# A change to a kernel

A Trainium2 kernel in raw Bass. Each change is traced through the code before it is run; then its result is given, and at the end why.

## The inputs

The reference program's inputs, by name, type and shape:

~~~text
L0_attn_x: float32 [2, 2048, 256]
L0_attn_Wq: float32 [256, 256]
L0_attn_bq: float32 [256]
L0_attn_Wk: float32 [256, 256]
L0_attn_bk: float32 [256]
L0_attn_Wv: float32 [256, 256]
L0_attn_bv: float32 [256]
L0_attn_Wo: float32 [256, 256]
L0_attn_bo: float32 [256]
L0_ffn_wqkv: float32 [2, 256, 1536]
L0_ffn_q_scale: float32 [2, 64]
L0_ffn_k_scale: float32 [2, 64]
L0_ffn_wo: float32 [2, 512, 256]
L0_ffn_ln_g: float32 [2, 256]
L0_ffn_ln_b: float32 [2, 256]
L0_ffn_w1: float32 [2, 256, 1364]
L0_ffn_b1: float32 [2, 1364]
L0_ffn_w2: float32 [2, 682, 256]
L0_ffn_b2: float32 [2, 256]
~~~

## The kernel

This version passes the check below. Parts that the changes do not touch are left out, as marked.

~~~python
from contextlib import ExitStack
import concourse.bass as bass
import numpy as np
from concourse import mybir
F32 = mybir.dt.float32
BF16 = mybir.dt.bfloat16
F32R = mybir.dt.float32r
ACT = mybir.ActivationFunctionType
ALU = mybir.AluOpType
AX = mybir.AxisListType
P = 128
B, T, C = 2, 2048, 256
NT = B * T // P
TB = T // P
# ... lines 15 to 18 left out
def identities(nc, block, ident, identb, made):
    @block.gpsimd
    def _(pool):
        nc.gpsimd.memset(ident[:], 0.0).then_inc(made, 1)
        pool.wait_ge(made, 1)
        nc.gpsimd.affine_select(out=ident[:], in_=ident[:], compare_op=ALU.not_equal, fill=1.0,
                                base=0, pattern=[[-1, P]], channel_multiplier=1).then_inc(made, 1)
        pool.wait_ge(made, 2)
        nc.gpsimd.tensor_copy(identb[:], ident[:]).then_inc(made, 1)
UNROLL = 4
class Step:
    def __init__(self, t, skipped, turn, tiles):
        self.t, self.skipped, self.turn = t, skipped, turn
        self.tiles = tiles
    def exists(self, d):
        return 0 <= self.t + self.skipped + d < self.tiles
    def layer(self, d):
        return (self.t + self.skipped + d) // NT
    def first(self, d):
        return self.turn is None and (self.t + self.skipped + d) % NT < 2
    def position(self, d):
        v = (self.t + self.skipped + d) % NT // 2
        return v if self.turn is None else v + UNROLL // 2 * self.turn
    def tile(self, d):
# ... lines 43 to 48 stand in the diff
    def on(self, sem, per_step, when=lambda step: True):
        self.sems[sem.name] = (sem, per_step, when)
        self.fallen[sem.name] = 0
        return sem
    def upto(self, sem, count):
        self.eng.wait_ge(sem, count - self.fallen[sem.name])
    def fall(self, steps):
        for sem, per_step, when in self.sems.values():
# ... lines 57 to 60 left out
def walk(waiter, segments, tiles):
    t, skipped = segments[0][0], 0
    for first, steps, turns in segments:
# ... lines 64 to 75 left out
GROUP = 4
QKV_LEAD = 4
def project_phase(nc, ins, x_sb, V1, qk_dram, ident, identb):
    with ExitStack() as ctx:
        sb = lambda n, s, d=F32: ctx.enter_context(nc.sbuf_tensor(n, s, d))
        ps = lambda n, s, d=F32: ctx.enter_context(nc.psum_tensor(n, s, d))
        sem = nc.alloc_semaphore
        HD = D1 // 2
# ... lines 84 to 88 left out
        cos_sb = sb("cos1_sb", [P, TB, HD])
        sin_sb = sb("sin1_sb", [P, TB, 2, HD])
# ... lines 91 to 94 left out
        minus_half = sb("minus_half0", [P, 1])
# ... lines 96 to 98 left out
        qk = sb("qk0", [P, 2, 2 * C])
        qk_cos = sb("qk_cos", [P, 2, 2 * C])
        qk_sin = sb("qk_sin", [P, 2, 2 * C])
        qk_rot = sb("qk_rot0", [P, 2, 2 * C])
# ... lines 103 to 112 left out
        stats_made, mv_made, var_made, rstd_made, nmr_made = (sem(f"{n}0_made") for n in ("stats", "mv", "var", "rstd", "nmr"))
        xn_made, xT_in_psum, xT_rounded, xT_split = sem("xn0_made"), sem("xT0_in_psum"), sem("xT0_rounded"), sem("xT0_split")
        proj_done, qk_copied, v_copied = sem("proj0_done"), sem("qk0_copied"), sem("v0_copied")
# ... lines 116 to 123 left out
        exists = lambda v: 0 <= v < NT
# ... lines 125 to 127 left out
        def _(sp):
# ... lines 129 to 131 left out
            for g in range(NT // GROUP):
                b, tokens = g * GROUP // TB, slice(g * GROUP % TB * P, (g * GROUP % TB + GROUP) * P)
                sp.wait_ge(qkT_split, GROUP * (g + 1))
                for part, tile in enumerate((hiT, loT)):
                    for c in range(4):
                        heads = slice(b * H1 + c % 2 * (H1 // 2), b * H1 + (c % 2 + 1) * (H1 // 2))
                        rows = qk_dram[c // 2, part, heads].rearrange("h d t -> (h d) t")
# ... lines 139 to 142 left out
        def _(dve):
            for t in steps:
# ... lines 145 to 178 left out
                if exists(t - 2):
                    v = t - 2
                    g, at = v // GROUP, v % GROUP
# ... lines 182 to 243 left out
        def _(act):
# ... lines 245 to 248 left out
            for t in steps:
                if exists(t + 1):
                    s = (t + 1) % 2
                    act.wait_ge(xT_in_psum, t + 2)
                    nc.scalar.copy(xT_hi[:, s], psT[:, s, 0:C]).then_inc(xT_rounded, 1)
                if exists(t + 2):
                    s = (t + 2) % 4
                    act.wait_ge(nmr_made, t + 3)
                    nc.scalar.activation(xn[:, s], x_sb[:, t + 2, :], ACT.Identity, bias=nmr[:, s:s + 1], scale=rstd[:, s:s + 1]).then_inc(xn_made, 1)
                if t == -2:
                    act.wait_ge(weights_loaded, 16)
                    nc.scalar.copy(w_hi[:], w_sb[:]).then_inc(w_rounded, 1)
                    act.wait_ge(bias_loaded, 16)
                    nc.scalar.copy(bias_hi[:], bias_sb[:]).then_inc(w_rounded, 1)
                if exists(t):
# ... lines 264 to 267 left out
                    nc.scalar.copy(qk[:, s], psQK[:, s]).then_inc(qk_copied, 1)
                    nc.scalar.copy(V1[:, b * H1:(b + 1) * H1, t % TB, :], psV[:, s, 0:C].rearrange("p (h d) -> p h d", h=H1)).then_inc(v_copied, 1)
                if exists(t - 2):
                    v = t - 2
                    g, at = v // GROUP, v % GROUP
# ... lines 273 to 275 left out
                    nc.scalar.copy(hiT[:, g % 2, :, at * P:(at + 1) * P], psR[:, v % 2].rearrange("p (c t) -> p c t", c=4)).then_inc(qkT_rounded, 1)
SPLIT_ROWS = 3 * D1
SCORE_ROWS = SPLIT_ROWS + 2
SECOND = P // 2
BLOCKS = T // 512
BANKS1 = 3
UNITS = 2
PROBS = 8
# ... lines 284 to 289 left out
def mask_and_shift(nc, pool, mask_sb, shift_sb):
    mask_made, shift_made = nc.alloc_semaphore("mask_made"), nc.alloc_semaphore("shift_made")
    nc.gpsimd.memset(shift_sb[:], 0.0).then_inc(shift_made, 1)
    pool.wait_ge(shift_made, 1)
    nc.gpsimd.affine_select(out=shift_sb[:, 0], in_=shift_sb[:, 0], compare_op=ALU.not_equal, fill=1.0,
                            base=1, pattern=[[-1, P]], channel_multiplier=1)
    nc.gpsimd.affine_select(out=shift_sb[:, 1], in_=shift_sb[:, 1], compare_op=ALU.not_equal, fill=1.0,
# ... lines 297 to 306 stand in the diff
        ps = lambda n, s, d=F32: ctx.enter_context(nc.psum_tensor(n, s, d))
        sem = nc.alloc_semaphore
        q_stack = sb("q_stack", [P, BODY, T], F32R)
        k_stack = sb("k_stack", [P, BODY, T], F32R)
        v_ones = sb("v_ones", [P, BODY, TB, VW])
        probs = sb("probs", [P, PROBS, 512])
# ... lines 313 to 322 left out
        for_max_loaded, for_scores_loaded, rows_loaded = ([sem(f"{name}_loaded{slot}") for slot in range(BODY)] for name in ("for_max", "for_scores", "rows"))
# ... lines 324 to 413 left out
        def _(pe):
# ... lines 415 to 423 left out
            def score_for_max(r, tile, block_of_keys, begun=None):
# ... lines 425 to 428 left out
                rows = slice(SECOND, SECOND + SPLIT_ROWS)
# ... lines 430 to 442 left out
            def score(r, s, j):
                item = BLOCKS * (TB * r + s) + j
# ... lines 445 to 468 left out
            def step(r, d, s, left, first=False):
# ... lines 470 to 499 left out
        def _(act):
# ... lines 501 to 510 left out
            def head(r, n, left):
                for d, s in steps():
# ... lines 513 to 515 left out
                    for j in range(BLOCKS):
                        if (d, s, j) == (0, ROWS_STEP, 3) and left >= 1:
                            place = [what[3] for what in aux_items(left)].index("rows")
# ... lines 519 to 527 left out
        def _(dve):
# ... lines 529 to 540 left out
            def write_output(r, n, unit):
                next_item()
                item = aux[:, unit, 0].rearrange("p (c j d) -> p c j d", c=4, j=4)
# ... lines 544 to 566 left out
def output_phase(nc, ins, x_sb, QO, ident, x1_dram, load_weights):
    with ExitStack() as ctx:
        sb = lambda n, s, d=F32: ctx.enter_context(nc.sbuf_tensor(n, s, d))
        ps = lambda n, s, d=F32: ctx.enter_context(nc.psum_tensor(n, s, d))
        sem = nc.alloc_semaphore
# ... lines 572 to 580 left out
        minus_half = sb("minus_half2", [P, 1])
# ... lines 582 to 588 left out
        stats_made, mv_made, var_made, rstd_made, nmr_made = ([sem(f"{x}2{j}_made") for j in range(2)] for x in ("stats", "mv", "var", "rstd", "nmr"))
# ... lines 590 to 635 left out
        def _(act):
# ... lines 637 to 640 left out
            for st in walk(w, OUT_SEGMENTS, NT):
# ... lines 642 to 644 left out
                if st.exists(2):
                    b = (st.t + 2) % 2
                    nc.scalar.copy(o_tile[:, st.slot(2)].rearrange("p (h d) -> p h d", d=D1),
                                   QO[:, b * H1:(b + 1) * H1, st.position(2), :]).then_inc(o_made, 1)
# ... lines 649 to 655 left out
        def _(dve):
# ... lines 657 to 659 left out
            def minus_mean_rstd(j, v, s):
                w.upto(rstd_made[j], v + 1)
                nc.vector.scalar_tensor_tensor(nmr[:, j, s:s + 1], mv[:, j, s, 0:1], -1.0, rstd[:, j, s:s + 1], ALU.mult, ALU.mult).then_inc(nmr_made[j], 1)
            def statistics(j, v, s, src):
                nc.vector.bn_stats(stats[:, j, s, :], src).then_inc(stats_made[j], 1)
# ... lines 665 to 667 left out
            for st in walk(w, OUT_SEGMENTS, NT):
# ... lines 669 to 672 left out
                if st.exists(-3):
                    w.upto(y_normed_made, t - 2)
                    x1_tile = x1_sb[:, (t - 3) % 2, st.position(-3), :]
                    nc.vector.tensor_tensor(x1_tile, y_normed[:, st.slot(-3)], x_sb[:, st.tile(-3), :], ALU.add).then_inc(x1_written, 1)
# ... lines 677 to 686 left out
LAYERS = 2
SPLIT_STEPS = (-2, -1)
H2, D2 = 8, 64
INNER = H2 * D2
HID = 682
HW = HID // P
HR = P // 2
# ... lines 694 to 701 stand in the diff
         + [(f"PT{j}", 0, "act" if j % 2 == 0 else "dve", 4 + j) for j in range(4)]
         + [("q", 2, "act", 0), ("k", 2, "act", 1), ("v", 2, "act", 2), ("hT", -1, "act", 3), ("oT", 0, "act", 0)]
         + [(f"H{j}", -1, "act", 1 + j) for j in range(3)]
         + [(f"S{j}", 1, "dve", 4 + j) for j in range(4)]
# ... lines 706 to 708 left out
BANK_OF = {name: b for name, _, _, b in ITEMS}
# ... lines 710 to 712 left out
SEGMENTS = ((-2, 5, 0), (3, UNROLL, 6), (27, 8, 0), (35, UNROLL, 6), (59, 8, 0))
# ... lines 714 to 716 left out
    before = sum((turns - 1) * steps for first, steps, turns in SEGMENTS if turns and first < NT)
    return step.t + before + d - (LAYERS - 1) * NT
def item_counts():
    ready, freed, n = {}, {}, {"ready": {"act": 0, "dve": 0}, "freed": {"act": 0, "dve": 0}}
    t, skipped = SEGMENTS[0][0], 0
    for first, steps, turns in SEGMENTS:
        for _ in range(steps):
            step = Step(t, skipped, None, LAYERS * NT)
# ... lines 725 to 736 left out
class Weights:
    def __init__(self, nc, ctx):
        sb = lambda n, s, d=F32: ctx.enter_context(nc.sbuf_tensor(n, s, d))
        sem = nc.alloc_semaphore
# ... lines 741 to 755 left out
    def x1_places(self, free_space):
        places, at = [], 0
# ... lines 758 to 778 left out
def feed_forward_phase(nc, weights, x_sb, free_space, x1_dram, x1_places, mask_sb, shift_sb, ident, identb):
    with ExitStack() as ctx:
        sb = lambda n, s, d=F32: ctx.enter_context(nc.sbuf_tensor(n, s, d))
        sem = nc.alloc_semaphore
        wqkv_sb, wo_sb, w1_sb, w2_sb = weights.wqkv, weights.wo, weights.w1, weights.w2
        qks_sb, cos_sb, sin_sb, b2_sb = weights.qk_scale, weights.cos, weights.sin, weights.b2
# ... lines 785 to 795 left out
        in_free = buffers_in(free_space)
        after_split = [buffers_in(wqkv_sb[:, l].rearrange("p k n -> p (k n)")) for l in range(LAYERS)]
        zero_col = sb("zero_col", [P, 1])
        minus_half = sb("minus_half3", [P, 2 * H2])
# ... lines 800 to 802 left out
        wqkv_hi = sb("wqkv3_hi", [P, LAYERS, NC, 3 * INNER], F32R)
        wqkv_lo = sb("wqkv3_lo", [P, LAYERS, NC, 3 * INNER], F32R)
        squares = in_free(2, INNER)
        qk = in_free(2, INNER)
# ... lines 807 to 817 stand in the diff
        sums = sb("sums3", [P, 4, 2])
        rsums = sb("rsums3", [P, 4, 2])
        PT = after_split[1](4, 2, 2, P)
        oT = after_split[0](4, P)
        x_mid = in_free(4, C)
# ... lines 823 to 835 left out
        ps = [ctx.enter_context(nc.psum_tensor(f"bank{b}", [P, 512], F32)) for b in range(BANKS)]
        bank = lambda name: ps[BANK_OF[name]]
        for_act, for_dve = sem("items_for_act"), sem("items_for_dve")
        by_act, by_dve = sem("read_by_act"), sem("read_by_dve")
        ready_sem, freed_sem = {"act": for_act, "dve": for_dve}, {"act": by_act, "dve": by_dve}
        loaded_pe, loaded_act, loaded_dve, loaded_pool = weights.loaded_pe, weights.loaded_act, weights.loaded_dve, weights.loaded_pool
# ... lines 842 to 847 stand in the diff
        gate_made, x_b2_made, norm2_floor, var_made = sem("gate_made"), sem("x_b2_made"), sem("norm2_floor_made"), sem("var3_made")
        wqkv_rounded, wqkv_split, xT_rounded = sem("wqkv_rounded"), sem("wqkv_split"), sem("xT_rounded")
        fstats_made, fmv_made, fvar_made, frstd_made, fnmr_made = (sem(f"{x}_made") for x in ("fstats", "fmv", "fvar", "frstd", "fnmr"))
        first_layer_done, last_x_written = sem("first_layer_done"), sem("last_x_written")
        ready, freed = item_counts()
        block = ctx.enter_context(nc.Block())
        @block.sync
        def _(sp):
            sp.wait_ge(first_layer_done, 1)
            for tiles, place, loaded in x1_places[:-1]:
                sp.dma_start(place, x1_dram[:, tiles]).then_inc(loaded, 16)
        @block.gpsimd
# ... lines 860 to 872 stand in the diff
                    w.upto(hmv_made, t)
                    nc.gpsimd.tensor_scalar(var_eps[:], mv[:, 1:2], EPS, None, ALU.add).then_inc(var_made, 1)
                    w.upto(var_made, t)
                    nc.gpsimd.tensor_tensor(out=rstd[:], in0=var_eps[:], in1=minus_half[:, 0:1], op=ALU.pow).then_inc(hrstd_made, 1)
                    nc.gpsimd.tensor_tensor(out=x_sb[:, st.tile(-1), :], in0=x_mid[:, st.slot(-1)], in1=b2_sb[:, st.layer(-1)], op=ALU.add).then_inc(x_b2_made, 1)
                if last_layer(-2)(st):
                    n = nth_last(st, -2)
                    w.upto(fmv_made, n + 1)
                    nc.gpsimd.tensor_scalar(fvar_eps[:], fmv[:, st.slot(-2), 1:2], EPS, None, ALU.add).then_inc(fvar_made, 1)
                    w.upto(fvar_made, n + 1)
                    nc.gpsimd.tensor_tensor(out=frstd[:, st.slot(-2)], in0=fvar_eps[:], in1=minus_half[:, 0:1], op=ALU.pow).then_inc(frstd_made, 1)
# ... lines 884 to 899 stand in the diff
            w.on(by_act, len(FREES["act"])), w.on(by_dve, len(FREES["dve"]))
            w.on(x_staged, 1), w.on(rotary_done, 1)
            last_in_bank = {}
            pe.wait_ge(loaded_pe[0], 16 * 4)
            def read(name, v):
                w.upto(freed_sem[FREED_BY[name]], freed[name, v])
            def begin(name, v):
                before = last_in_bank.get(BANK_OF[name])
                if before:
                    read(*before)
                last_in_bank[BANK_OF[name]] = (name, v)
                return bank(name)
            def end(instruction, name):
                instruction.then_inc(ready_sem[READY_FOR[name]], 1)
            for st in walk(w, SEGMENTS, LAYERS * NT):
# ... lines 915 to 930 left out
                if st.exists(-1):
                    read("Y", t - 1)
                    out = begin("shift", t - 1)
                    last = nc.tensor.matmul(out[:, 0:P], shift_sb[:, 0], x_mid[:, st.slot(-1), P:C], start=True, stop=st.first(-1))
                    if not st.first(-1):
                        last = nc.tensor.matmul(out[:, 0:P], shift_sb[:, 1], x_mid[:, st.slot(-3), P:C], start=False, stop=True)
                    end(last, "shift")
                if st.exists(0):
                    for j in range(4):
# ... lines 940 to 946 stand in the diff
                    if st.turn is None and t == SPLIT_STEPS[1] + 1:
                        pe.wait_ge(wqkv_split, 6)
                    read("xT", t + 2)
                    L = st.layer(2)
                    for a, name in enumerate(("q", "k", "v")):
# ... lines 952 to 959 left out
                if st.exists(-1):
                    read("shift", t - 1)
                    out = begin("hT", t - 1)
                    for k in range(NC):
                        last = nc.tensor.transpose(out[:, k * P:(k + 1) * P], hn[:, k * P:(k + 1) * P], ident[:])
                    end(last, "hT")
                if st.exists(0):
# ... lines 967 to 979 stand in the diff
                    for j in range(3):
                        out = begin(f"H{j}", t - 1)
                        for i, chunk in enumerate((2 * j, 2 * j + 1, HW + 2 * j, HW + 2 * j + 1) if j < 2 else (HW - 1, 2 * HW, 2 * HW - 1)):
                            for k in range(NC):
                                last = nc.tensor.matmul(out[:, i * P:(i + 1) * P], w1_sb[:, st.layer(-1), k, chunk * P:(chunk + 1) * P], hT[:, k],
                                                        start=(k == 0), stop=(k == NC - 1))
                        end(last, f"H{j}")
# ... lines 987 to 1001 stand in the diff
                    for c in range(4):
                        last = nc.tensor.matmul(out[:, 0:C], oT[:, c], wo_sb[:, st.layer(0), c], start=(c == 0), stop=(c == 3))
                    end(last, "Y")
                if st.exists(-1):
# ... lines 1006 to 1008 left out
                    for c in range(HC):
                        rows = slice(0, P if c < HW else HR)
# ... lines 1011 to 1013 left out
        def _(act):
# ... lines 1015 to 1019 left out
            def item(name, v):
                w.upto(for_act, ready[name, v])
                return bank(name)
            def round_wqkv(layer):
                act.wait_ge(loaded_pe[layer], 16 * 4)
                for a in range(3):
                    columns = slice(a * INNER, (a + 1) * INNER)
                    nc.scalar.copy(wqkv_hi[:, layer, :, columns], wqkv_sb[:, layer, :, columns]).then_inc(wqkv_rounded, 1)
            for st in walk(w, SEGMENTS, LAYERS * NT):
# ... lines 1029 to 1031 left out
                if st.exists(2):
                    src = item("xT", t + 2)
                    s = st.slot(2, 2)
                    nc.scalar.copy(xT_hi[:, s, P:P + 1], zero_col[:] if st.first(2) else carry_hi[:, st.slot(0)])
                    nc.scalar.copy(xT_hi[:, s, 0:P], src[:, 0:P])
                    nc.scalar.copy(carry_hi[:, st.slot(2)], src[:, C - 1:C])
                    nc.scalar.copy(xT_hi[:, s, P + 1:], src[:, P:C - 1]).then_inc(xT_rounded, 1)
                if st.exists(1):
# ... lines 1040 to 1054 stand in the diff
                    for k in range(NC):
                        last = nc.scalar.activation(hT[:, k], src[:, k * P:(k + 1) * P], ACT.Identity,
                                                    bias=lnb_sb[:, st.layer(-1), k:k + 1], scale=lng_sb[:, st.layer(-1), k:k + 1])
                    last.then_inc(by_act, 1)
                if st.exists(0):
                    src = item("oT", t)
                    nc.scalar.copy(oT[:].rearrange("p c t -> p (c t)"), src[:]).then_inc(by_act, 1)
                if st.exists(2):
                    src = item("v", t + 2)
                    nc.scalar.copy(v_sb[:, st.slot(2)], src[:]).then_inc(by_act, 1)
# ... lines 1065 to 1070 left out
                if st.exists(-1):
                    for j in range(3):
                        src = item(f"H{j}", t - 1)
                        for i in range(2):
                            chunk = 2 * j + i
                            if chunk < HW:
                                last = nc.scalar.activation(gate[:, chunk], src[:, (2 + i) * P:(3 + i) * P], ACT.Gelu,
                                                            bias=b1_sb[:, st.layer(-1), HW + chunk:HW + chunk + 1])
                            else:
                                last = nc.scalar.activation(gate[0:HR, chunk], src[HR:P, P:2 * P], ACT.Gelu, bias=b1_sb[HR:P, st.layer(-1), 2 * HW:])
                        last.then_inc(gate_made, 1)
# ... lines 1082 to 1091 stand in the diff
        def _(dve):
            w = Waiter(dve)
            w.on(for_dve, sum(r == "dve" for r in READY_FOR.values()))
            for s_, n in ((squares_made, 2), (sin_rnorm_made, 3), (gate_made, 3), (hrstd_made, 1), (x_b2_made, 1),
# ... lines 1096 to 1105 stand in the diff
                return bank(name)
            def split_wqkv(layer):
                for a in range(3):
                    dve.wait_ge(wqkv_rounded, 3 * layer + a + 1)
                    columns = slice(a * INNER, (a + 1) * INNER)
                    nc.vector.tensor_tensor(wqkv_lo[:, layer, :, columns], wqkv_sb[:, layer, :, columns],
                                            wqkv_hi[:, layer, :, columns], ALU.subtract).then_inc(wqkv_split, 1)
            def hidden(st, j):
                t = st.t
                w.upto(gate_made, 3 * (t - 1) + j + 1)
                for i in range(2):
                    chunk = 2 * j + i
                    rows, column = (slice(0, P), chunk) if chunk < HW else (slice(0, HR), 2 * HW)
                    last = nc.vector.scalar_tensor_tensor(act_T[rows, chunk], bank(f"H{j}")[rows, i * P:(i + 1) * P],
                                                          b1_dve[rows, st.layer(-1), column:column + 1], gate[rows, chunk], ALU.add, ALU.mult)
                last.then_inc(by_dve, 1)
            for st in walk(w, SEGMENTS, LAYERS * NT):
# ... lines 1123 to 1125 left out
                if st.exists(2):
                    w.upto(xT_rounded, t + 3)
                    src, s = item("xT", t + 2), st.slot(2, 2)
# ... lines 1129 to 1131 left out
                    nc.vector.tensor_tensor(xT_lo[:, s, P + 1:], src[:, P:C - 1], xT_hi[:, s, P + 1:], ALU.subtract).then_inc(by_dve, 1)
                if st.exists(-1):
# ... lines 1134 to 1137 left out
                    nc.vector.bn_stats(stats[:, 1], up[:, 0:P]).then_inc(hstats_made, 1)
                    w.upto(hstats_made, t)
                    nc.vector.bn_aggr(mv[:], stats[:]).then_inc(hmv_made, 1)
                if last_layer(-2)(st):
                    if not st.exists(-1):
                        dve.drain().then_inc(last_x_written, 1)
                        dve.wait_ge(last_x_written, 1)
                    nc.vector.bn_stats(fstats[:, st.slot(-2)], x_sb[:, st.tile(-2), :]).then_inc(fstats_made, 1)
                if last_layer(-3)(st):
                    w.upto(frstd_made, nth_last(st, -3) + 1)
                    nc.vector.scalar_tensor_tensor(fnmr[:, st.slot(-3)], fmv[:, st.slot(-3), 0:1], -1.0, frstd[:, st.slot(-3)], ALU.mult, ALU.mult).then_inc(fnmr_made, 1)
                if last_layer(-2)(st):
# ... lines 1150 to 1179 stand in the diff
                if t == SPLIT_STEPS[1] and st.turn is None:
# ... lines 1181 to 1200 stand in the diff
                if st.exists(-1):
                    src = item("F", t - 1)
                    w.upto(x_b2_made, t)
                    nc.vector.tensor_tensor(x_sb[:, st.tile(-1), :], src[:, 0:C], x_sb[:, st.tile(-1), :], ALU.add).then_inc(by_dve, 1)
def final_phase(nc, x_sb, x1_dram, x1_places, out):
    sem = nc.alloc_semaphore
    sum_made_dve, sum_made_pool, out_stored = sem("sum_made_dve"), sem("sum_made_pool"), sem("out_stored")
    out_tiles = out.rearrange("b (t p) c -> p (b t) c", p=P)
    STEP = 3
    pieces = []
    for n, (tiles, place, loaded) in enumerate(x1_places):
        for at in range(tiles.start, tiles.stop, STEP):
            end = min(at + STEP, tiles.stop)
            pieces.append((slice(at, end), place[:, at - tiles.start:end - tiles.start], loaded, n in (1, 2)))
    by_dve, by_pool = ([p for p in pieces if p[3] == late] for late in (False, True))
    with ExitStack() as ctx:
        block = ctx.enter_context(nc.Block())
        @block.sync
        def _(sp):
            tiles, place, loaded = x1_places[-1]
            sp.dma_start(place, x1_dram[:, tiles]).then_inc(loaded, 16)
# ... lines 1222 to 1229 left out
        def _(pool):
            for here, place, loaded, _ in by_pool:
                pool.wait_ge(loaded, 16)
                nc.gpsimd.tensor_tensor(out=x_sb[:, here], in0=x_sb[:, here], in1=place, op=ALU.add).then_inc(sum_made_pool, 1)
        @block.vector
        def _(dve):
            for here, place, loaded, _ in by_dve:
                dve.wait_ge(loaded, 16)
                nc.vector.tensor_tensor(x_sb[:, here], x_sb[:, here], place, ALU.add).then_inc(sum_made_dve, 1)
def program(nc, ins, out):
    with ExitStack() as ctx:
        hold = lambda c, n, s, d=F32: c.enter_context(nc.sbuf_tensor(n, s, d))
# ... lines 1242 to 1248 stand in the diff
        rows_dram = nc.dram_tensor("rows_dram", (NH, 2, T), F32).ap()
        with ExitStack() as till_fed:
            QO = hold(till_fed, "QO", [P, NH, TB, D1])
            with ExitStack() as heads:
                V1 = hold(heads, "V1", [P, NH, TB, D1])
# ... lines 1254 to 1261 left out
def kernel(**inputs):
# ... lines 1263 to 1270 left out
    half = np.arange(0, D2, 2, dtype=f32)
    inv2 = (f32(1.0) / f32(10000.0) ** (half / f32(D2))).astype(f32)
    fr2 = pos[:, None] * inv2[None, :]
    base = (half + f32(0.4 * D2)) / f32(1.4 * D2)
    power = (pos - f32(T // 2)) / f32(P // 2)
    scale = (base[None, :] ** power[:, None]).astype(f32)
# ... lines 1277 to 1314 left out
~~~

## The check

Each version is built for the chip and then run in the instruction-level simulator with its race detector on. The run must end, and the outputs must be finite and agree with the reference within bounds. A version can fail by a data race, a semaphore race, a deadlock, NaN or inf, wrong values, a read of memory that it has not written, or a refusal by the build. The simulator fills memory that was never written with NaN and refuses most reads of bytes that still belong to an earlier tile. The race detector takes semaphore waits and drains, with what follows from them, as order. Queue order serves between TensorE's matmuls and transposes, except in the row-tile case below; on another engine it does not order a compute instruction's write after an earlier compute instruction's read, whatever the distance. It also counts as data races, when nothing orders them, two engines on one PSUM bank and 32-partition quadrant, reads included; two matmuls from different row tiles of one tiling mode into one bank and quadrant; and two Pool instructions in which different Q7 cores both read or both write the same 16 partitions, the cores being counted from each operand's start partition. A wait on an engine's compute instruction covers its earlier compute instructions. Most reads of SBUF or PSUM bytes last written under another tensor's name are refused, padding included.

## Change 1, to the kernel above

~~~diff
--- before.py
+++ after.py
@@ -43,6 +43,16 @@
         return (self.t + self.skipped + d) % 2 * TB + self.position(d)
     def slot(self, d, n=4):
         return (self.t + d) % n
+    def current(self, d):
+        return self.slot(d) // 2
+    def key_blocks(self, d):
+        return (self.current(d),) if self.first(d) else (0, 1)
+    def tile_of_pair(self, d):
+        return (self.t + self.skipped + d) % 2
+    def table(self, d):
+        return (self.t + self.skipped + d) // 2 % 2
+    def pair(self, d):
+        return (self.t + d) // 2
 class Waiter:
     def __init__(self, eng):
         self.eng, self.sems, self.fallen = eng, {}, {}
@@ -297,10 +307,11 @@
                             base=-(P - 1), pattern=[[-1, P]], channel_multiplier=1)
     nc.gpsimd.memset(mask_sb[:], 0.0).then_inc(mask_made, 1)
     pool.wait_ge(mask_made, 1)
-    nc.gpsimd.affine_select(out=mask_sb[:, :, 0:P], in_=mask_sb[:, :, 0:P], compare_op=ALU.is_ge, fill=NO_KEY,
-                            base=0, pattern=[[0, 2], [1, P]], channel_multiplier=-1)
-    nc.gpsimd.affine_select(out=mask_sb[:, :, P:], in_=mask_sb[:, :, P:], compare_op=ALU.is_ge, fill=NO_KEY,
-                            base=0, pattern=[[0, 2], [-1, P]], channel_multiplier=1)
+    for keys in (slice(0, P), slice(2 * P, 3 * P)):
+        nc.gpsimd.affine_select(out=mask_sb[:, keys], in_=mask_sb[:, keys], compare_op=ALU.is_ge, fill=NO_KEY,
+                                base=0, pattern=[[1, P]], channel_multiplier=-1)
+    nc.gpsimd.affine_select(out=mask_sb[:, P:2 * P], in_=mask_sb[:, P:2 * P], compare_op=ALU.is_ge, fill=NO_KEY,
+                            base=0, pattern=[[-1, P]], channel_multiplier=1)
 def attention_phase(nc, qk_dram, rows_dram, QO, V1, mask_sb, shift_sb, ident):
     with ExitStack() as ctx:
         sb = lambda n, s, d=F32: ctx.enter_context(nc.sbuf_tensor(n, s, d))
@@ -694,8 +705,8 @@
 HC = HW + 1
 assert HID % P <= HR
 W1_CHUNKS = 2 * HW + 1
-NO_KEY = -1e30
-PAIRS = ((0, 2), (4, 6), (1, 3), (5, 7))
+NO_KEY, NO_SCORE = 1e30, 3e38
+PAIRS = ((0, 2), (1, 3), (4, 6), (5, 7))
 PLACE = {h: (j, u) for j, pair in enumerate(PAIRS) for u, h in enumerate(pair)}
 BANKS = 8
 ITEMS = ([("xT", 2, "act", 0), ("qT", 1, "act", 1), ("kT", 1, "act", 2), ("shift", -1, "dve", 3)]
@@ -807,11 +818,14 @@
         qk_cos = in_free(2, INNER)
         qk_sin = in_free(2, INNER)
         qk_rot = squares
+        qks_swapped = in_free(LAYERS, 2, D2)
+        cos_table = sb("cos_table", [P, 2, 2, D2])
+        sin_table = sb("sin_table", [P, 2, 2, D2])
         norm2 = sb("norm2", [P, 2 * H2])
         norm2_min = sb("norm2_min", [P, 2 * H2])
-        rnorm = sb("rnorm", [P, 2 * H2])
+        rnorm = sb("rnorm", [P, 2, 2 * H2])
         qT = after_split[0](4, P)
-        kT = sb("kT3", [P, 4, 4, P])
+        kT = sb("kT3", [P, 2, 2, 4, P])
         v_sb = in_free(4, INNER)
         probs = after_split[0](4, 2, 2 * P)
         negmax = sb("negmax3", [P, 4, 2])
@@ -842,6 +856,7 @@
         zero_made, half_made, qscale_made = (sem(f"{x}3_made") for x in ("zero", "half", "qscale"))
         x_staged, rotary_done = sem("x_staged"), sem("rotary_done")
         squares_made, norm2_made, sin_rnorm_made = sem("squares_made"), sem("norm2_made"), sem("sin_rnorm_made")
+        qk_copied, scales_made, cos_table_made, sin_table_made = (sem(n) for n in ("qk3_copied", "scales_made", "cos_table_made", "sin_table_made"))
         cos_made, rot_made = sem("cos3_made"), sem("rot3_made")
         max_made, exps_made, rsums_made = sem("max3_made"), sem("exps3_made"), sem("rsums3_made")
         hstats_made, hmv_made, hrstd_made = sem("hstats_made"), sem("hmv_made"), sem("hrstd_made")
@@ -860,13 +875,21 @@
         def _(pool):
             w = Waiter(pool)
             w.on(norm2_made, 1), w.on(hmv_made, 1)
-            w.on(norm2_floor, 1), w.on(var_made, 1)
+            w.on(norm2_floor, 1), w.on(var_made, 1), w.on(qk_copied, 2)
+            w.on(sin_table_made, 1, lambda step: step.exists(2) and step.tile_of_pair(2) == 0)
             w.on(fmv_made, 1, last_layer(-2)), w.on(fvar_made, 1, last_layer(-2))
             nc.gpsimd.memset(minus_half[:], -0.5).then_inc(half_made, 1)
             nc.gpsimd.memset(zero_col[:], 0.0).then_inc(zero_made, 1)
             pool.wait_ge(half_made, 1)
             nc.gpsimd.tensor_copy(x_stage[:, 0], x_sb[:, 0, :]).then_inc(x_staged, 1)
             pool.wait_ge(loaded_pool, 16 * 2)
+            def rotary_tables(place, layer, position):
+                by_half = lambda a: a.rearrange("p a (s d) -> p a s d", s=2)
+                for table, source, scales, made in ((cos_table, cos_sb, qks_sb, cos_table_made), (sin_table, sin_sb, qks_swapped, sin_table_made)):
+                    nc.gpsimd.tensor_tensor(out=by_half(table[:, place]), in0=source[:, position].unsqueeze(2).to_broadcast([P, 2, 2, D2 // 2]),
+                                            in1=by_half(scales[:, layer]), op=ALU.mult).then_inc(made, 1)
+            pool.wait_ge(scales_made, 2)
+            rotary_tables(0, 0, 0)
             for st in walk(w, SEGMENTS, LAYERS * NT):
                 t = st.t
                 if st.exists(-1):
@@ -884,16 +907,21 @@
                 if st.exists(3):
                     nc.gpsimd.tensor_copy(x_stage[:, st.slot(3, 2)], x_sb[:, st.tile(3), :]).then_inc(x_staged, 1)
                 if st.exists(2):
-                    w.upto(norm2_made, t + 3)
+                    if st.tile_of_pair(2) == 0:
+                        w.upto(sin_table_made, st.pair(2) + 1)
+                    w.upto(qk_copied, 2 * (t + 3))
                     q4 = qk[:].rearrange("p a (h d) -> p a h d", d=D2)
                     o4 = qk_sin[:].rearrange("p a (h d) -> p a h d", d=D2)
                     for lo, hi in ((0, D2 // 2), (D2 // 2, 0)):
                         nc.gpsimd.tensor_tensor(out=o4[:, :, :, lo:lo + D2 // 2], in0=q4[:, :, :, hi:hi + D2 // 2],
-                                                in1=sin_sb[:, st.position(2)].unsqueeze(2).to_broadcast([P, 2, H2, D2 // 2]),
+                                                in1=sin_table[:, st.table(2), :, lo:lo + D2 // 2].unsqueeze(2).to_broadcast([P, 2, H2, D2 // 2]),
                                                 op=ALU.mult).then_inc(sin_rnorm_made, 1)
+                    w.upto(norm2_made, t + 3)
                     nc.gpsimd.tensor_scalar(norm2_min[:], norm2[:], 1e-24, None, ALU.max).then_inc(norm2_floor, 1)
                     w.upto(norm2_floor, t + 3)
-                    nc.gpsimd.tensor_tensor(out=rnorm[:], in0=norm2_min[:], in1=minus_half[:], op=ALU.pow).then_inc(sin_rnorm_made, 1)
+                    nc.gpsimd.tensor_tensor(out=rnorm[:, st.slot(2, 2)], in0=norm2_min[:], in1=minus_half[:], op=ALU.pow).then_inc(sin_rnorm_made, 1)
+                if st.exists(3) and st.tile_of_pair(3) == 0:
+                    rotary_tables(st.table(3), st.layer(3), st.position(3))
         @block.tensor
         def _(pe):
             w = Waiter(pe)
@@ -940,7 +968,7 @@
                         read(f"S{j}", t)
                         out = begin(f"PT{j}", t)
                         for u in range(2):
-                            for kb in range(1 if st.first(0) else 0, 2):
+                            for kb in st.key_blocks(0):
                                 last = nc.tensor.transpose(out[:, (2 * u + kb) * P:(2 * u + kb + 1) * P], probs[:, j, u, kb * P:(kb + 1) * P], ident[:])
                         end(last, f"PT{j}")
                 if st.exists(2):
@@ -967,13 +995,14 @@
                     for j in range(4):
                         read(f"PT{j}", t)
                     out = begin("oT", t)
+                    blocks = st.key_blocks(0)
                     for c in range(4):
-                        for kb in range(1 if st.first(0) else 0, 2):
+                        for kb in blocks:
                             for half in range(2):
                                 j, u = PLACE[2 * c + half]
                                 last = nc.tensor.matmul(out[half * D2:(half + 1) * D2, c * P:(c + 1) * P],
-                                                        v_sb[:, st.slot(0 if kb else -2), (2 * c + half) * D2:(2 * c + half + 1) * D2], PT[:, j, u, kb],
-                                                        start=(kb == 0 or st.first(0)), stop=(kb == 1), tile_position=(0, half * D2))
+                                                        v_sb[:, st.slot(0) % 2 + 2 * kb, (2 * c + half) * D2:(2 * c + half + 1) * D2], PT[:, j, u, kb],
+                                                        start=(kb == blocks[0]), stop=(kb == blocks[-1]), tile_position=(0, half * D2))
                     end(last, "oT")
                 if st.exists(-1):
                     read("hT", t - 1)
@@ -987,15 +1016,19 @@
                 if st.exists(1):
                     read("qT", t + 1)
                     read("kT", t + 1)
-                    for j in range(4):
-                        out = begin(f"S{j}", t + 1)
-                        nc.tensor.matmul(out[:], identb[:], mask_sb[:].rearrange("p a k -> p (a k)"), start=True, stop=False, skip_group_check=True)
-                        for u, h in enumerate(PAIRS[j]):
-                            rows = slice(h % 2 * D2, (h % 2 + 1) * D2)
-                            for kb in range(1 if st.first(1) else 0, 2):
-                                last = nc.tensor.matmul(out[:, (2 * u + kb) * P:(2 * u + kb + 1) * P], qT[rows, h // 2, :],
-                                                        kT[rows, st.slot(1 if kb else -1), h // 2, :], start=False, stop=(u == 1 and kb == 1), skip_group_check=True)
-                        end(last, f"S{j}")
+                    blocks = st.key_blocks(1)
+                    n_keys = P * len(blocks)
+                    for both in ((0, 1), (2, 3)):
+                        outs = [begin(f"S{j}", t + 1) for j in both]
+                        for u in range(2):
+                            for j, out in zip(both, outs):
+                                h = PAIRS[j][u]
+                                rows = slice(h % 2 * D2, (h % 2 + 1) * D2)
+                                at = 2 * u * P + blocks[0] * P
+                                last = nc.tensor.matmul(out[:, at:at + n_keys].rearrange("p (b k) -> p b k", k=P), qT[rows, h // 2, :],
+                                                        kT[rows, st.slot(1) % 2, blocks[0]:blocks[-1] + 1, h // 2, :], start=True, stop=True)
+                                if u == 1:
+                                    end(last, f"S{j}")
                 if st.exists(0):
                     read("oT", t)
                     out = begin("Y", t)
@@ -1040,15 +1073,16 @@
                     src = item("qT", t + 1)
                     nc.scalar.copy(qT[:].rearrange("p c t -> p (c t)"), src[:]).then_inc(by_act, 1)
                     src = item("kT", t + 1)
-                    nc.scalar.copy(kT[:, st.slot(1)].rearrange("p c t -> p (c t)"), src[:]).then_inc(by_act, 1)
+                    nc.scalar.copy(kT[:, st.slot(1) % 2, st.current(1)].rearrange("p c t -> p (c t)"), src[:]).then_inc(by_act, 1)
                 if st.exists(0):
+                    blocks = slice(st.key_blocks(0)[0], st.key_blocks(0)[-1] + 1)
                     for j in (0, 2):
                         src = item(f"PT{j}", t).rearrange("p (u b q) -> p u b q", u=2, b=2)
-                        b0 = 1 if st.first(0) else 0
-                        nc.scalar.copy(PT[:, j, :, b0:], src[:, :, b0:]).then_inc(by_act, 1)
+                        nc.scalar.copy(PT[:, j, :, blocks], src[:, :, blocks]).then_inc(by_act, 1)
                 if st.exists(2):
                     for a, name in enumerate(("q", "k")):
                         src = item(name, t + 2)
+                        nc.scalar.copy(qk[:, a], src[:]).then_inc(qk_copied, 1)
                         nc.scalar.activation(squares[:, a], src[:], ACT.Square).then_inc(squares_made, 1)
                 if st.exists(-1):
                     src = item("hT", t - 1)
@@ -1082,10 +1116,9 @@
                 if st.exists(1):
                     for j in range(4):
                         w.upto(max_made, 4 * (t + 1) + j + 1)
-                        src = bank(f"S{j}")
-                        b0 = P if st.first(1) else 0
-                        for u, h in enumerate(PAIRS[j]):
-                            last = nc.scalar.activation(probs[:, j, u, b0:], src[:, u * 2 * P + b0:(u + 1) * 2 * P], ACT.Exp,
+                        keys = slice(st.key_blocks(1)[0] * P, (st.key_blocks(1)[-1] + 1) * P)
+                        for u in range(2):
+                            last = nc.scalar.activation(probs[:, j, u, keys], probs[:, j, u, keys], ACT.Exp, scale=-1.0,
                                                         bias=negmax[:, j, u:u + 1], accum_out=sums[:, j, u:u + 1])
                         last.then_inc(exps_made, 1)
         @block.vector
@@ -1096,10 +1129,13 @@
                           (hstats_made, 1), (cos_made, 1), (rot_made, 1), (exps_made, 4), (rsums_made, 4), (xT_rounded, 1)):
                 w.on(s_, n)
             w.on(fstats_made, 1, last_layer(-2)), w.on(frstd_made, 1, last_layer(-3))
+            w.on(cos_table_made, 1, lambda step: step.exists(2) and step.tile_of_pair(2) == 0)
             dve.wait_ge(loaded_dve, 48)
             for l in range(LAYERS):
-                nc.vector.tensor_scalar(qks_sb[:, l, 0], qks_sb[:, l, 0], 8.0, None, ALU.mult).then_inc(qscale_made, 1)
+                nc.vector.tensor_scalar(qks_sb[:, l, 0], qks_sb[:, l, 0], -8.0, None, ALU.mult).then_inc(qscale_made, 1)
             dve.wait_ge(qscale_made, LAYERS)
+            nc.vector.tensor_scalar(qks_swapped[:, :, :, 0:D2 // 2], qks_sb[:, :, :, D2 // 2:], -1.0, None, ALU.mult).then_inc(scales_made, 1)
+            nc.vector.tensor_copy(qks_swapped[:, :, :, D2 // 2:], qks_sb[:, :, :, 0:D2 // 2]).then_inc(scales_made, 1)
             def item(name, v):
                 if READY_FOR[name] == "dve":
                     w.upto(for_dve, ready[name, v])
@@ -1150,30 +1186,27 @@
                     w.upto(fstats_made, nth_last(st, -2) + 1)
                     nc.vector.bn_aggr(fmv[:, st.slot(-2)], fstats[:, st.slot(-2)]).then_inc(fmv_made, 1)
                 if st.exists(0):
+                    blocks = slice(st.key_blocks(0)[0], st.key_blocks(0)[-1] + 1)
                     for j in (1, 3):
                         src = item(f"PT{j}", t).rearrange("p (u b q) -> p u b q", u=2, b=2)
-                        b0 = 1 if st.first(0) else 0
-                        nc.vector.tensor_copy(PT[:, j, :, b0:], src[:, :, b0:]).then_inc(by_dve, 1)
+                        nc.vector.tensor_copy(PT[:, j, :, blocks], src[:, :, blocks]).then_inc(by_dve, 1)
                 if st.exists(-1):
                     w.upto(hrstd_made, t)
                     nc.vector.tensor_scalar(hn[:, 0:P], mid[:, 0:P], mv[:, 0:1], rstd[:], ALU.subtract, ALU.mult)
                     nc.vector.tensor_scalar(hn[:, P:C], up[:, 0:P], mv[:, 0:1], rstd[:], ALU.subtract, ALU.mult).then_inc(by_dve, 1)
                 if st.exists(2):
+                    if st.tile_of_pair(2) == 0:
+                        w.upto(cos_table_made, st.pair(2) + 1)
                     for a, name in enumerate(("q", "k")):
                         w.upto(squares_made, 2 * (t + 2) + a + 1)
-                        nc.vector.tensor_tensor(qk[:, a].rearrange("p (h d) -> p h d", d=D2), bank(name)[:].rearrange("p (h d) -> p h d", d=D2),
-                                                qks_sb[:, st.layer(2), a].unsqueeze(1).to_broadcast([P, H2, D2]), ALU.mult).then_inc(by_dve, 1)
+                        nc.vector.tensor_tensor(qk_cos[:, a].rearrange("p (h d) -> p h d", d=D2), bank(name)[:].rearrange("p (h d) -> p h d", d=D2),
+                                                cos_table[:, st.table(2), a].unsqueeze(1).to_broadcast([P, H2, D2]), ALU.mult).then_inc(by_dve, 1)
                     nc.vector.tensor_reduce(norm2[:], squares[:].rearrange("p a (h d) -> p (a h) d", d=D2), AX.X, ALU.add).then_inc(norm2_made, 1)
-                if st.exists(2):
-                    w.upto(sin_rnorm_made, 3 * (t + 2) + 1)
-                    nc.vector.tensor_tensor(qk_cos[:].rearrange("p a (h d) -> p a h d", d=D2 // 2), qk[:].rearrange("p a (h d) -> p a h d", d=D2 // 2),
-                                            cos_sb[:, st.position(2)].unsqueeze(2).to_broadcast([P, 2, 2 * H2, D2 // 2]), ALU.mult).then_inc(cos_made, 1)
+                    dve.drain().then_inc(cos_made, 1)
                     w.upto(cos_made, t + 3)
                     w.upto(sin_rnorm_made, 3 * (t + 2) + 2)
-                    for half, op in ((0, ALU.subtract), (1, ALU.add)):
-                        of_half = lambda a: a.rearrange("p a (h s d) -> p a h s d", s=2, d=D2 // 2)[:, :, :, half]
-                        last = nc.vector.tensor_tensor(of_half(qk_cos), of_half(qk_cos), of_half(qk_sin), op)
-                    last.then_inc(rot_made, 1)
+                    nc.vector.tensor_tensor(qk_rot[:, 0], qk_cos[:, 0], qk_sin[:, 0], ALU.add)
+                    nc.vector.tensor_tensor(qk_cos[:, 1], qk_cos[:, 1], qk_sin[:, 1], ALU.add).then_inc(rot_made, 1)
                 if st.exists(-1):
                     for j in range(3):
                         hidden(st, j)
@@ -1181,20 +1214,28 @@
                     split_wqkv(1)
                 for j in range(4):
                     if st.exists(1):
-                        src = item(f"S{j}", t + 1).rearrange("p (u k) -> p u k", u=2)
-                        nc.vector.tensor_reduce(negmax[:, j], src[:, :, P if st.first(1) else 0:], AX.X, ALU.max, negate=True).then_inc(max_made, 1)
+                        src = item(f"S{j}", t + 1)
+                        blocks = st.key_blocks(1)
+                        n_keys, mask_at = P * len(blocks), P if len(blocks) == 1 or st.current(1) == 0 else 0
+                        for u, h in enumerate(PAIRS[j]):
+                            at = blocks[0] * P
+                            last = nc.vector.tensor_tensor_reduce(out=probs[:, j, u, at:at + n_keys], in0=src[:, 2 * u * P + at:2 * u * P + at + n_keys],
+                                                                  in1=mask_sb[:, mask_at:mask_at + n_keys], scale=rnorm[:, st.slot(1, 2), h:h + 1], scalar=NO_SCORE,
+                                                                  op0=ALU.add, op1=ALU.min, accum_out=negmax[:, j, u:u + 1])
+                        last.then_inc(max_made, 1)
                     if j == 1 and st.exists(2):
                         w.upto(rot_made, t + 3)
                         w.upto(sin_rnorm_made, 3 * (t + 2) + 3)
-                        nc.vector.tensor_tensor(qk_rot[:].rearrange("p a (h d) -> p (a h) d", d=D2), qk_cos[:].rearrange("p a (h d) -> p (a h) d", d=D2),
-                                                rnorm[:].unsqueeze(2).to_broadcast([P, 2 * H2, D2]), ALU.mult).then_inc(rotary_done, 1)
+                        nc.vector.tensor_tensor(qk_rot[:, 1].rearrange("p (h d) -> p h d", d=D2), qk_cos[:, 1].rearrange("p (h d) -> p h d", d=D2),
+                                                rnorm[:, st.slot(2, 2), H2:].unsqueeze(2).to_broadcast([P, H2, D2]), ALU.mult).then_inc(rotary_done, 1)
                 for j in range(4):
                     if st.exists(1):
                         w.upto(exps_made, 4 * (t + 1) + j + 1)
                         nc.vector.reciprocal(rsums[:, j], sums[:, j]).then_inc(rsums_made, 1)
                         w.upto(rsums_made, 4 * (t + 1) + j + 1)
-                        p4 = probs[:, j, :, P if st.first(1) else 0:]
-                        nc.vector.tensor_tensor(p4, p4, rsums[:, j].unsqueeze(2).to_broadcast([P, 2, P if st.first(1) else 2 * P]), ALU.mult).then_inc(by_dve, 1)
+                        blocks = st.key_blocks(1)
+                        p4 = probs[:, j, :, blocks[0] * P:(blocks[-1] + 1) * P]
+                        nc.vector.tensor_tensor(p4, p4, rsums[:, j].unsqueeze(2).to_broadcast([P, 2, P * len(blocks)]), ALU.mult).then_inc(by_dve, 1)
                     if j == 1 and st.exists(0):
                         src = item("Y", t)
                         nc.vector.tensor_tensor(x_mid[:, st.slot(0)], src[:, 0:C], x_sb[:, st.tile(0), :], ALU.add).then_inc(by_dve, 1)
@@ -1242,7 +1283,7 @@
         x_sb = hold(ctx, "x_sb", [P, NT, C])
         ident = hold(ctx, "ident", [P, P])
         identb = hold(ctx, "identb", [P, P], BF16)
-        mask_sb = hold(ctx, "mask_sb", [P, 2, 2 * P], BF16)
+        mask_sb = hold(ctx, "mask_sb", [P, 3 * P])
         shift_sb = hold(ctx, "shift_sb", [P, 2, P])
         x1_dram = nc.dram_tensor("x1_dram", (P, NT, C), F32).ap()
         qk_dram = nc.dram_tensor("qk_dram", (2, 2, NH, D1, T), F32).ap()
~~~

### Trace

1. Hunks in order.
- `Step`: helpers `current`, `key_blocks`, `tile_of_pair`, `table`, `pair`.
- `mask_and_shift`: mask becomes `[P, 3P]`, previous/current/previous.
- Constants: `NO_KEY` positive, `NO_SCORE` added, `PAIRS` reordered.
- Buffers: `qks_swapped`, `cos_table`, `sin_table`, two-slot `rnorm`, new `kT` shape.
- Semaphores: `qk_copied`, `scales_made`, two table semaphores.
- Pool: tables built per pair; sine waits for `qk_copied`; `rnorm` slotted.
- PE: PT, oT and S loops over `key_blocks`; S has no mask matmul and runs banks 4/5, then 6/7.
- ACT: `kT` place, PT blocks, `qk` copy, Exp in place on `probs`.
- DVE: scale -8, swapped scales, cosine from PSUM, drain, adds, `tensor_tensor_reduce` into `probs`.
- `program`: `mask_sb` fp32.

2. Block indices. Do the new physical blocks name the right keys? Tile v=0: slot 0, `current` 0, first, blocks (0,). v=2: slot 2, `current` 1, blocks (0,1), where block 0 holds v=0. v=4: slot 0, `current` 0, so block 0 is current and block 1 holds v=2. Loop 3 to 26 skips 20 tiles, a multiple of 4, so v=32 again has `current` 0 and one block. `kT[:, st.slot(1) % 2, st.current(1)]` and `v_sb[:, st.slot(0) % 2 + 2 * kb]` agree with this. No block is read unwritten: first tiles use only block 0 in S, `probs`, PT and oT.

3. Mask. The middle slice keeps q-k>=0 (current, causal); the outer slices keep k-q>=0 (previous). For `current` 1, `mask_at`=0 gives previous, current; for `current` 0 or one block, `mask_at`=P gives current, previous. All three selects follow the memset wait and touch disjoint columns. That matches.

4. Score matmuls. Can row tiles meet in a bank? S0 has heads 0,2 (rows 0-63), S1 heads 1,3 (rows 64-127), S2 heads 4,6, S3 heads 5,7. Each bank sees a single row tile. `begin` first waits for PT{j} of that bank. With `start=True` on u=1 the bits are cleared but not the data, as the Trainium skill's PSUM page states, and each u is one complete matmul. The output, at most 256 fp32 columns per matmul, fits the bank. Ends come in order S0, S1, S2, S3, so `ready` counts hold. `begin("S1")` before S0's end needs only PT1's copy, which DVE makes before it waits for S. No cycle.

5. oT. Start is on `blocks[0]`, stop on `blocks[-1]`. A start for the next c clears bits over the bank's two quadrants, but the previous c is already complete. The halves lie in different quadrants. `PLACE` follows the new `PAIRS`.

6. Arithmetic. The sine table low half is sin·(-s_hi), high half sin·s_lo; `o4` low takes q high. So low = q_lo·s_lo·cos − q_hi·s_hi·sin, high = q_hi·s_hi·cos + q_lo·s_lo·sin, as before with one ADD. q carries -8, so S is the negated score without q's norm; `scale=rnorm[...h]` supplies it, and k is normalised in `qk_rot[:, 1]`. Min over negated scores is −max, and Exp with `scale=-1.0` and bias `negmax` gives exp(s−max). The mask stays hugely positive whether scale comes before or after the add. First value `NO_SCORE` is neutral for min.

7. `qks_swapped` and tables. Does Pool read `cos_sb` and `qks_sb` too early? DVE does `dve.wait_ge(loaded_dve, 48)`, then scales, waits `qscale_made`, writes both halves with `scales_made`; Pool waits 2. The lines naming which loads count into `loaded_dve` are left out; DVE formerly read cosine and scales under that same wait. Ordering passes through `scales_made`.

8. Table counts. Before the loop each table semaphore gets 1. At t=-2, v=0: wait pair 0+1=1. Pool's t=-1 end builds v=2, count 2, slot 1. At t=0: wait (0+2)//2+1=2. Loop t=3..6: v=5,6,7,8; waits 4 and 5; builds for v=6 and 8: two per turn, and the `when` predicate also counts two. Overwrite: pair 2 (slot 0) is built at t=1, after `norm2_made` for v=3, which follows DVE's cosine reads of v=0,1. Pool's own sine reads of those were awaited by DVE through `sin_rnorm_made` before that reduce. Closed.

9. `squares`/`qk_rot` aliasing. DVE's `tensor_reduce` reads `squares`, then `qk_rot[:, 0]` overwrites it on the same queue. Is this write-after-read bare? No: `dve.drain().then_inc(cos_made, 1)` and `w.upto(cos_made, t + 3)` stand between, one increment per step. The drain also covers the `qk_cos` writes that both adds read. `qk_rot[:, 1]` waits for `rot_made`.

10. Reuse of `qk`, `qk_sin`, `qk_cos` in the next step. ACT writes `qk` only after `item("qT", t + 1)` and kT; PE made those after `rotary_done`, which DVE posts after `sin_rnorm_made` reaches 3(t+2)+3. So Pool's reads of `qk` and DVE's reads of `qk_sin` and `qk_cos` are over. Pool's next sine write waits for the new `qk_copied`, 2(t+3): 2 at t=-2. DVE's next `qk_cos` write waits for `squares_made`, downstream of the same chain.

11. `rnorm`. DVE reads slot (t+1)%2 in step t; Pool rewrites that slot in step t+1 for v=t+3. Pool first waits `norm2_made` of step t+1, which DVE issues after step t's score reads, so the wait covers them. The value read was awaited the step before at j=1. `norm2_min` is protected by the same chain.

12. `probs`, now first written by DVE. PE transposes of v=t read `probs`; DVE writes v=t+1 after `item(f"S{j}", t + 1)`, whose matmul follows those transposes on TensorE. ACT waits `max_made`, rewrites in place; DVE waits `exps_made`. The first write, at t=-1, falls on layer 0's `wqkv_sb`, read by DVE's split. The line with PE's first wait on that split is left out; PE's q, k and v use its result before S(0). `negmax` rewrite follows last step's `exps_made`.

13. PSUM. ACT copies and squares q and k before `squares_made`; DVE reads only after it, so no overlap on banks 0 and 1. The S scores are now read from their banks by DVE alone. Every `by_act` and `by_dve` increment keeps its place. `tensor_tensor_reduce` has one PSUM input (S) and one SBUF input. The Trainium skill allows a [P, 1] scalar operand on VectorE but does not say whether this builder call accepts one as `scale`.

14. Space. Tables add 2 KiB, the mask 512 bytes, `rnorm` 64 bytes, and `qks_swapped` 1 KiB of `free_space`. The capacity left is not shown.

15. Weighing. No fault was found in order, counts or values. The riskiest new access is `qk_rot[:, 0]` over `squares`, closed by the drain and `w.upto(cos_made, t + 3)`. What remains open is space and the `scale` operand. Forecast: the version should pass.

Verdict before the run: it passes the check (chance of passing: 83 in 100).

### Result

The version passed the check. It also gave the right result on a Trainium2 chip.

## Why change 1 passed

A near version failed with a data race:

~~~text
RaceCondition: Single-core race (core 0)
READ(QO) without proper synchronization with prior op WRITE(QO) which is DVE instruction #1582, but this READ is only synchronized with DVE instructions through #1581.
Prior Instruction I-11120 : DVE TensorTensor wait:S[squares_made]>=1 out=[dt.float32@QO_set+2560:[[8192, 128], [1, 512]]] in=[dt.float32@bank0_set:[[512, 128], [1, 512]], dt.float32@cos_table_set:[[256, 128], [0, 8], [1, 64]]] op=AluOpType.mult  update:S[read_by_dve]++1
[cut]
~~~

From that version to this one:

~~~diff
--- before.py
+++ after.py
@@ -858,5 +858,5 @@
         squares_made, norm2_made, sin_rnorm_made = sem("squares_made"), sem("norm2_made"), sem("sin_rnorm_made")
         qk_copied, scales_made, cos_table_made, sin_table_made = (sem(n) for n in ("qk3_copied", "scales_made", "cos_table_made", "sin_table_made"))
-        rot_made = sem("rot3_made")
+        cos_made, rot_made = sem("cos3_made"), sem("rot3_made")
         max_made, exps_made, rsums_made = sem("max3_made"), sem("exps3_made"), sem("rsums3_made")
         hstats_made, hmv_made, hrstd_made = sem("hstats_made"), sem("hmv_made"), sem("hrstd_made")
@@ -1127,5 +1127,5 @@
             w.on(for_dve, sum(r == "dve" for r in READY_FOR.values()))
             for s_, n in ((squares_made, 2), (sin_rnorm_made, 3), (gate_made, 3), (hrstd_made, 1), (x_b2_made, 1),
-                          (hstats_made, 1), (rot_made, 1), (exps_made, 4), (rsums_made, 4), (xT_rounded, 1)):
+                          (hstats_made, 1), (cos_made, 1), (rot_made, 1), (exps_made, 4), (rsums_made, 4), (xT_rounded, 1)):
                 w.on(s_, n)
             w.on(fstats_made, 1, last_layer(-2)), w.on(frstd_made, 1, last_layer(-3))
@@ -1203,4 +1203,6 @@
                                                 cos_table[:, st.table(2), a].unsqueeze(1).to_broadcast([P, H2, D2]), ALU.mult).then_inc(by_dve, 1)
                     nc.vector.tensor_reduce(norm2[:], squares[:].rearrange("p a (h d) -> p (a h) d", d=D2), AX.X, ALU.add).then_inc(norm2_made, 1)
+                    dve.drain().then_inc(cos_made, 1)
+                    w.upto(cos_made, t + 3)
                     w.upto(sin_rnorm_made, 3 * (t + 2) + 2)
                     nc.vector.tensor_tensor(qk_rot[:, 0], qk_cos[:, 0], qk_sin[:, 0], ALU.add)
~~~

The easiest place to break is the DVE run that now produces `qk_cos` straight from PSUM. Two `tensor_tensor` multiplies write `qk_cos[:, a]`, `tensor_reduce` reads `squares`, and then the adds read `qk_cos` and the first add writes `qk_rot[:, 0]`, which is `squares` under another name. All of it is on one engine, and the VectorE page of the Trainium skill says that the pipeline flush between ops does not make a same-engine read-after-write safe.

`dve.drain().then_inc(cos_made, 1)` and `w.upto(cos_made, t + 3)` supply the order. One increment is made per step in which `st.exists(2)` holds, so the first trip, t = -2, waits for 1.

The near version lacks exactly those two lines and the semaphore. Its message reports a READ of `QO` against DVE instruction #1582, a multiply of `bank0` by `cos_table` that increments `read_by_dve`: the q half of `qk_cos`, placed in the freed `QO` space. The reader was synchronized only through #1581. The message is cut off before it names that reader; the first add, `qk_cos[:, 0]` plus `qk_sin[:, 0]`, is the only printed instruction that reads that half. The old cosine product carried `cos_made` itself; here the multiplies' increments go to `by_dve`, on which DVE does not wait there.

The trace in hindsight. The forecast was right, and step 9 decided it: it names the drain and wait, and both hazards they close. The counts of step 8 hold: in the first turn v=6 waits at t=4 for 3+1=4 and v=8 waits at t=6 for 4+1=5, and under `st.exists(3) and st.tile_of_pair(3) == 0` t=3 builds v=6 and t=5 builds v=8. Steps 7 and 12 rest partly on left-out lines. The run settles the doubts of steps 13 and 14, the `scale` operand and the space.

To carry over. When a VectorE product loses its own completion semaphore because its increment now frees a PSUM bank, check that a drain or wait still stands before the next VectorE instruction that reads it, and before one that overwrites an aliased buffer just read.
